# A change to a kernel

A Trainium2 kernel in raw Bass. Each change is traced through the code before it is run; then its result is given, and at the end why.

## The inputs

The reference program's inputs, by name, type and shape:

~~~text
L0_attn_x: float32 [8, 512, 128]
L0_attn_w_qkv: float32 [384, 128]
L0_attn_b_qkv: float32 [384]
L0_attn_w_out: float32 [128, 128]
L0_attn_b_out: float32 [128]
L0_ffn_w_gate: float32 [352, 128]
L0_ffn_w_up: float32 [352, 128]
L0_ffn_w_down: float32 [128, 352]
L1_attn_slope_rate: float32 [8, 1, 1]
L1_attn_qkvu_w: float32 [512, 128]
L1_attn_qkvu_b: float32 [512]
L1_attn_out_w: float32 [128, 128]
L1_attn_out_b: float32 [128]
L1_attn_theta: float32 [8, 1, 16]
L1_ffn_w_gate: float32 [352, 128]
L1_ffn_w_up: float32 [352, 128]
L1_ffn_w_down: float32 [128, 352]
L2_attn_Wq: float32 [128, 128]
L2_attn_Wk: float32 [128, 128]
L2_attn_Wv: float32 [128, 128]
L2_attn_Wo: float32 [128, 128]
L2_attn_pek: float32 [257, 8]
L2_attn_pev: float32 [257, 8]
L2_ffn_wqkv: float32 [2, 128, 1536]
L2_ffn_q_scale: float32 [2, 64]
L2_ffn_k_scale: float32 [2, 64]
L2_ffn_wo: float32 [2, 512, 128]
L2_ffn_ln_g: float32 [2, 128]
L2_ffn_ln_b: float32 [2, 128]
L2_ffn_w1: float32 [2, 128, 682]
L2_ffn_b1: float32 [2, 682]
L2_ffn_w2: float32 [2, 341, 128]
L2_ffn_b2: float32 [2, 128]
L3_attn_wq: float32 [128, 128]
L3_attn_bq: float32 [128]
L3_attn_wu: float32 [128, 128]
L3_attn_bu: float32 [128]
L3_ffn_router_w: float32 [8, 128]
L3_ffn_w1: float32 [8, 128, 512]
L3_ffn_w2: float32 [8, 512, 128]
~~~

## The kernel

This version passes the check below. Parts that the changes do not touch are left out, as marked.

~~~python
from contextlib import ExitStack
import numpy as np
import concourse.bass as bass
from concourse import mybir
F32 = mybir.dt.float32
BF16 = mybir.dt.bfloat16
I32 = mybir.dt.int32
U32 = mybir.dt.uint32
ALU = mybir.AluOpType
ACT = mybir.ActivationFunctionType
AX = mybir.AxisListType
P = 128
B, S, D = 8, 512, 128
# ... lines 14 to 16 left out
HD = D // H
SPLITS = 3
KR = 6 * HD
NEG = -1e30
LQ = 64
FF = 352
# ... lines 23 to 32 left out
        self.stack.__exit__(*a)
        if self.sems and a[0] is None:
            self.nc.clear_and_free_semaphores(self.sems)
            self.nc.all_engine_barrier()
    def sb(self, name, shape, dt=F32):
        return self.stack.enter_context(self.nc.sbuf_tensor(f"{self.stage}_{name}", shape, dt))
    def ps(self, name, shape, dt=F32):
        return self.stack.enter_context(self.nc.psum_tensor(f"{self.stage}_{name}", shape, dt))
    def sem(self, name):
        self.sems.append(self.nc.alloc_semaphore(name=f"{self.stage}_{name}"))
        return self.sems[-1]
    def block(self):
        return self.stack.enter_context(self.nc.Block())
def host_constants():
    q = np.arange(P)[:, None]
    k = np.arange(P)[None, :]
    c = {}
    c["ident"] = np.eye(P, dtype=np.float32)
    c["causal"] = np.where(k <= q, 0.0, NEG).astype(np.float32)
    pos = np.arange(S)
    hi, lo = (pos // 16) * 16.0, (pos % 16) * 1.0
    one = np.ones(S)
    c["alibi_q"] = np.stack([one, one, -hi, -lo]).astype(np.float32)
    c["alibi_k"] = np.stack([hi, lo, one, one]).astype(np.float32)
    r = q % LQ
    near = (k >= r) & (k <= r + LQ)
    c["band"] = np.stack([np.where(near & ok, 0.0, NEG) for ok in (True, (q >= LQ) | (k >= LQ))], 1).astype(np.float32)
    kk = np.arange(2 * P)[None, :] - P
    c["tril_incl"] = (q <= k).astype(np.float32)
    c["ones"] = np.ones((P, P), np.float32)
    c["tok_idx"] = np.broadcast_to(np.arange(S, dtype=np.float32), (P, S)).copy()
    c["head_blocks"] = ((np.arange(P)[:, None] // 32) == (np.arange(64)[None, :] // 16)).astype(np.float32)
# ... lines 65 to 73 stand in the diff
    sel = np.zeros((SPLITS * HD, HD), np.float32)
    for s in range(SPLITS):
        sel[s * HD:(s + 1) * HD] = np.eye(HD)
    c["part_sum"] = sel
    c["expert_idx"] = np.broadcast_to(np.arange(8, dtype=np.float32) - 8, (P, 8)).copy()
    f = np.float32
    half = np.arange(0, 64, 2, dtype=f)
    inv = (f(1.0) / (f(10000.0) ** (half / f(64)))).astype(f)
    t = np.arange(S, dtype=f)
    fr = t[:, None] * inv[None, :]
    fr = np.concatenate([fr, fr], -1).astype(f)
    base = ((half + f(0.4 * 64)) / f(1.4 * 64)).astype(f)
    power = ((t - f(S // 2)) / f(32)).astype(f)
    sc = (base[None, :] ** power[:, None]).astype(f)
    sc = np.concatenate([sc, sc], -1)
    sign = np.where(np.arange(64) < 32, -1.0, 1.0).astype(f)
    cos, sin = np.cos(fr), np.sin(fr)
    def tiles(a):
        return np.ascontiguousarray(a.astype(f).reshape(TB, P, 64).transpose(1, 0, 2))
    c["rot_qc"], c["rot_qs"] = tiles(cos * sc), tiles(sin * sc * sign)
    c["rot_kc"], c["rot_ks"] = tiles(cos / sc), tiles(sin / sc * sign)
    return c
def load_all(nc, pairs, stage):
    with Scope(nc, stage) as s:
        loaded = s.sem("loaded")
        block = s.block()
        @block.sync
        def _(sp):
            for dst, src in pairs:
                sp.dma_start(dst, src).then_inc(loaded, 16)
            sp.wait_ge(loaded, 16 * len(pairs))
def layernorm_stage(nc, stage, X, XN, XNT, ident):
# ... lines 106 to 219 left out
def softmax_heads(nc, stage, ident, qd3, kd3, out_d, mode, masks=None, extra=None, vall=None, skew=None):
    full = mode == "full"
    KX = KR + (4 if extra is not None else 0)
    def width(j):
        return S if full else (j + 1) * P
    with Scope(nc, stage) as s:
# ... lines 226 to 230 left out
        NPT = 5 if skew is not None else 4
        PTS = s.sb("PTS", [P, 2, 4, NPT, S])
# ... lines 233 to 242 left out
        scores_ready, max_ready, probs_ready = s.sem("scores_ready"), s.sem("max_ready"), s.sem("probs_ready")
        pt_ready, pt_by_dve, pt_by_act = s.sem("pt_ready"), s.sem("pt_by_dve"), s.sem("pt_by_act")
        v_read, v_ready, vr_ready = s.sem("v_read"), s.sem("v_ready"), s.sem("vr_ready")
# ... lines 246 to 273 left out
        def _(sp):
            def load(b, u, prev):
# ... lines 276 to 279 left out
                for t, src, runs in ((QS, qd3, ((0, 0, 24), (24, 0, 16), (40, 0, 8))),
                                     (KS, kd3, ((0, 0, 8), (8, 0, 8), (16, 0, 8), (24, 8, 8), (32, 8, 8), (40, 16, 8)))):
                    for r0, p0, n in runs:
                        if full:
# ... lines 284 to 310 left out
            def store_band(hd, h, visit):
                sp.wait_ge(probs_ready, 4 * (hd + 1))
# ... lines 313 to 356 left out
        def _(pool):
# ... lines 358 to 365 left out
            def quad(b, u, prev):
                qd = 4 * b + u
                if not full:
                    if not (isinstance(b, int) and qd < 2):
                        pool.wait_ge(pv_done, qd - 1)
                    pool.tensor_copy(VR[:, u % 2, :, :, 0:HD],
                                     vall[:, ds(qd, 1), :, :].rearrange("p a h (j d) -> p (a h) j d", d=HD)).then_inc(vr_ready, 1)
            if not full:
                batches(pool, quad, lambda: None)
        def q_blk(sl, h, j):
            if full:
                return QS[:, sl, :].rearrange("p (n g) -> p n g", g=4)[:, j * P:(j + 1) * P, h]
            return QS[:, sl, h * S + j * P:h * S + (j + 1) * P]
        def k_all(sl, h, j):
            if full:
# ... lines 381 to 383 left out
        def _(pe):
# ... lines 385 to 387 left out
            def turn(qd, n):
                N = 16 * qd + n
                h, j = n // 4, n % 4
                pe.wait_ge(probs_ready, N + 1)
# ... lines 392 to 396 left out
                for kb in range(width(j) // P):
                    last = pe.transpose(pt_ps[:, n % 2, kb * P:(kb + 1) * P],
                                        PR[:, n % NPR, OFF + kb * P:OFF + (kb + 1) * P], ident[:])
                last.then_inc(pt_ready, 1)
            def pv(qd, sl, kb):
                if kb == 0:
                    pe.wait_ge(pt_by_dve, 8 * (qd + 1))
                    pe.wait_ge(pt_by_act, 8 * (qd + 1))
                    pe.wait_ge(v_read if full else vr_ready, qd + 1)
# ... lines 406 to 409 left out
                q0 = 0 if full or kb == 4 else kb * P
                for h in range(4):
                    last = pe.matmul(o_ps[32 * h:32 * h + 32, q0:S], VR[:, sl, h, kb, :] if kb < 4 else skew["rel_v"][:],
                                     PTS[:, sl, h, kb, q0:S], start=(kb == 0), stop=(kb == NPT - 1), skip_group_check=True)
                if kb == NPT - 1:
# ... lines 415 to 432 left out
            def quad(b, u, prev):
# ... lines 434 to 437 left out
                if full:
                    if prev:
                        pe.wait_ge(v_read, qd)
                    for h in range(4):
                        for j in range(4):
                            c = (4 * h + j) * HD
                            last = pe.matmul(v_ps[:, c:c + HD], q_blk(sl, h, j)[0:SPLITS * HD], masks["part_sum"][:],
                                             start=True, stop=True)
                    last.then_inc(v_ready, 1)
                for n in range(16):
                    h, j = n // 4, n % 4
                    N = 16 * qd + n
                    if prev or n >= 4:
                        pe.wait_ge(probs_ready, N - 3)
# ... lines 452 to 455 left out
                    elif full:
                        last = pe.matmul(s_ps[:, n % 4, :], q_blk(sl, h, j), k_all(sl, h, j), start=True, stop=True)
                    else:
                        pe.matmul(s_ps[:, n % 4, 0:w], q_blk(sl, h, j), k_all(sl, h, j), start=True, stop=False)
                        last = pe.matmul(s_ps[:, n % 4, w - P:w], masks["ident_bf"][:], masks["causal_bf"][:],
# ... lines 461 to 480 left out
            def last():
# ... lines 482 to 486 left out
                for kb in range(NPT):
                    pv(4 * B - 1, 1, kb)
# ... lines 489 to 492 left out
        def copy_out(eng, is_act, qd, sl, n, done):
# ... lines 494 to 499 left out
            dst = PTS[:, sl, h, 0:w // P, j * P:(j + 1) * P]
# ... lines 501 to 506 left out
        def _(dve):
# ... lines 508 to 541 left out
            def copy_band(hd, sl, h):
                dve.wait_ge(band_turned, hd + 1)
                dve.tensor_copy(PTS[:, sl, h, 4, :], r_ps[:]).then_inc(band_copied, 1)
# ... lines 545 to 551 left out
        def _(act):
# ... lines 553 to 555 left out
            def quad(b, u, prev):
                sl = u % 2
                qd = 4 * b + u
                if full:
                    act.wait_ge(v_ready, qd + 1)
# ... lines 561 to 564 left out
                for n in range(16):
# ... lines 566 to 576 left out
                    act.activation(PR[:, n % NPR, OFF:OFF + w], s_ps[:, n % 4, 0:w], ACT.Exp,
                                   bias=nmax[:, n:n + 1]).then_inc(probs_ready, 1)
# ... lines 579 to 609 left out
def project_heads(nc, stage, XNT, heads, values=None, groups_apart=False):
    NH = len(heads)
    with Scope(nc, stage) as s:
        XT = s.sb("XT", [P, 2, S])
        full = s.sb("full", [P, S])
# ... lines 615 to 620 left out
        v_ready, v_read = s.sem("v_ready"), s.sem("v_read")
# ... lines 622 to 624 left out
        def _(sp):
            sp.sem_inc(parts_free, 1)
            with sp.Fori(0, B // 2) as i:
                for u in range(2):
                    b = 2 * i + u
                    sp.wait_ge(v_ready, 1 + 2 * i) if u == 0 else None
# ... lines 631 to 642 left out
        def _(pe):
            pe.sem_inc(v_ready, 1)
            with pe.Fori(0, B // 2) as i:
                for u in range(2):
# ... lines 647 to 652 left out
                    if values is not None:
# ... lines 654 to 656 left out
                        last.then_inc(v_ready, 1)
                    else:
                        pe.wait_ge(heads_ready, NH * (b + 1))
                        pe.sem_inc(v_ready, 1)
        @block.vector
        def _(dve):
            dve.sem_inc(heads_read, 1)
            with dve.Fori(0, B) as b:
                for n, (_, bias, scale, _) in enumerate(heads):
                    dve.wait_ge(heads_ready, NH * b + n + 1)
                    dst, src = full[:], h_ps[:, n, :]
                    if groups_apart:
                        dst = full[:].rearrange("p (q t g) -> p q t g", q=4, g=4)
# ... lines 670 to 676 left out
                    split_parts(dve, [parts[:, n, p, :] for p in range(SPLITS)], rest[:], full[:]).then_inc(split, 1)
                    dve.drain()
        @block.scalar
        def _(act):
            act.sem_inc(v_read, 1)
            with act.Fori(0, B) as b:
                act.wait_ge(v_ready, 2 + b)
# ... lines 684 to 688 left out
def project_out(nc, stage, X, out_d, w, bias, ones_row, full):
    with Scope(nc, stage) as s:
# ... lines 691 to 696 left out
        NLD = 2 * H if full else 2
        if full:
# ... lines 699 to 705 left out
        def _(sp):
            with sp.Fori(0, B // 2) as i:
                for u in range(2):
                    b = 2 * i + u
                    sp.wait_ge(y_ready, 1 + 2 * i) if u == 0 else None
                    for sums, t in ((False, O), (True, SUM)):
                        if full:
# ... lines 713 to 750 left out
def split_projection(nc, stage, XNT, jobs, values=None):
    NJ = len(jobs)
    N = NJ * B
    with Scope(nc, stage) as s:
# ... lines 755 to 758 left out
        v_ready, v_copied = s.sem("v_ready"), s.sem("v_copied")
# ... lines 760 to 765 left out
        def _(pe):
            for b in range(B):
# ... lines 768 to 772 left out
                if values is not None:
# ... lines 774 to 779 left out
                    last.then_inc(v_ready, 1)
        @block.scalar
        def _(act):
            for b in range(B):
# ... lines 784 to 793 left out
                if values is not None:
                    act.wait_ge(v_ready, b + 1)
# ... lines 796 to 816 left out
                sp.wait_ge(stored_too[k], ring_stored(N - 4 + k))
        @block.gpsimd
        def _(pool):
            for i in range(N):
                b = i // NJ
                pool.wait_ge(split, i + 1)
                for dst, table in jobs[i % NJ][3]:
                    for row, p in table[1::2]:
                        pool.dma_start(dst[b, row:row + HD, :].rearrange("d (h f) -> h d f", h=H), PARTS[:, i % 4, p, :]).then_inc(stored_too[i % 4], 16)
NQ = 4 * B
LEAD = 14
STEPS = 8 * NQ
def turned_attention(nc, stage, X, qd3, kd3, od, rd, w, bias, ident_bf, full, scale=1.0, vall=None, fixed=None,
                     mask=None, sel=None):
    KA = KR6 + (4 if fixed is not None else 0)
    KX = KA + MROWS
    with Scope(nc, stage) as s:
        QS, KS = s.sb("QS", [P, 2, 8 * S], BF16), s.sb("KS", [P, 2, 8 * S], BF16)
        PTS = s.sb("PTS", [P, 2, 4, TB, S])
        VR = s.sb("VR", [P, 2, 4, TB, 32])
        OS = s.sb("OS", [P, 2, S])
        O, RB = s.sb("O", [P, 2, S]), s.sb("RB", [P, 2, S])
        SC, BIAS = s.sb("SC", [P, 2, S // HD]), s.sb("BIAS", [P, 1, D])
        NM = s.sb("NM", [P, 2, TB, 2, 2])
        NMB = s.sb("NMB", [P, 2, TB, 2, 2, 2], BF16)
        MT = s.sb("MT", [8, 2, S], BF16)
        st_ps, s_ps, o_ps = s.ps("st_ps", [P, 3, S]), s.ps("s_ps", [P, 2, 2, S]), s.ps("o_ps", [P, S])
        KN = s.sb("KN", [P, 2, 8 * S], BF16) if full else KS
        loaded = [s.sem("loaded0"), s.sem("loaded1")]
        k_loaded, k_grouped = [s.sem("k_loaded0"), s.sem("k_loaded1")], s.sem("k_grouped")
        fixed_loaded, init_done = s.sem("fixed_loaded"), s.sem("init_done")
        scores_ready, max_ready, hilo = s.sem("scores_ready"), s.sem("max_ready"), s.sem("hilo")
# ... lines 849 to 855 stand in the diff
        r_loaded = [s.sem("r_loaded0"), s.sem("r_loaded1")]
        bias_loaded, biased = s.sem("bias_loaded"), s.sem("biased")
        normed, y_ready, added = s.sem("normed"), s.sem("y_ready"), s.sem("added")
        block = s.block()
        OD = H * (HD + 1) * S
        def quad_of(t, shift):
            return (t - shift) // 8 if t >= shift and (t - shift) % 8 == 0 and (t - shift) // 8 < NQ else None
        def batch_of(t, shift):
            return (t - shift) // 32 if t >= shift and (t - shift) % 32 == 0 and (t - shift) // 32 < B else None
        def max_turn(t):
            return quad_of(t, -5)
        def values_turn(t):
            return quad_of(t, 0) if full else None
        def out_turn(t):
            for i in range(2):
                if batch_of(t, 50 + 2 * i) is not None:
                    return 2 * batch_of(t, 50 + 2 * i) + i
        END = 32 * (B - 1) + 54
        ring, n = {}, 0
        for t in range(-LEAD, END):
            if t + LEAD < STEPS:
                ring["s", t + LEAD] = n
                n += 1
            for kind, k in (("m", max_turn(t)), ("v", values_turn(t)), ("y", out_turn(t))):
                if k is not None:
                    ring[kind, k] = n
                    n += 1
        users = {r: key for key, r in ring.items()}
        def freed(kind, k):
            return {"s": max_ready, "m": mt_copied, "v": vr_ready, "y": added}[kind], k + 1
        def q_cols(u, p):
            return 2 * u + p
        def cols(t, rows, buf, par, g, lo, n):
            r = t[64 * par:64 * par + rows, buf, :]
            if full and t is QS:
                return r.rearrange("p (c k) -> p c k", c=16)[:, lo // 32:(lo + n) // 32, 32 * g:32 * g + 32]
            return r[:, g * S + lo:g * S + lo + n]
        def width(j):
            return S if full else (j + 1) * P
        @block.sync
        def _(sp):
            def load(b, t, d, sem):
                for par in range(2):
                    dst = t[64 * par:64 * par + KR6, b % 2, :]
                    if full:
                        of = d[b].rearrange("r (c t) -> r c t", c=16)[:, :, 256 * par:256 * par + 256]
                        sp.dma_start(dst.rearrange("r (c t) -> r c t", c=16), of).then_inc(sem, 16)
                    else:
                        of = d[b].rearrange("r (g a t) -> r g a t", a=2, t=S)[:, :, par, :]
# ... lines 905 to 913 left out
            if fixed is not None:
                for t, src in ((QS, fixed[0]), (KS, fixed[1])):
                    for par in range(2):
                        r0 = 64 * par + KR6
# ... lines 918 to 921 left out
            for t in range(-LEAD, END):
                b = batch_of(t, 20)
                if b is not None and b + 2 < B and full:
# ... lines 925 to 927 left out
                if b is not None and b + 2 < B:
                    sp.wait_ge(st_ready, 64 * (b + 1))
                    if not full:
# ... lines 931 to 933 left out
                if T is not None:
                    sp.wait_ge(mt_copied, T + 1)
                    for par in range(2):
                        for p in range(2):
                            row, buf, g = 2 * (2 * p + par), (T // 4) % 2, q_cols(T % 4, p)
                            if full:
                                dst = QS[64 * par + KA:64 * par + KX, buf, :].rearrange("p (c k) -> p c k", c=16)[:, :, 32 * g:32 * g + 32]
                                sp.dma_start(dst, MT[row:row + 2, T % 2, :].rearrange("p (c k) -> p c k", c=16)).then_inc(mt_loaded[T % 2], 16)
                            else:
                                sp.dma_start(QS[64 * par + KA:64 * par + KX, buf, g * S:(g + 1) * S],
                                             MT[row:row + 2, T % 2, :]).then_inc(mt_loaded[T % 2], 16)
                T = quad_of(t, 9)
                if T is not None:
                    b, u = T // 4, T % 4
                    sp.wait_ge(o_copied, T + 1)
                    for h in range(4):
                        src = OS[32 * h:32 * h + HD + 1, T % 2, :]
                        if full:
# ... lines 952 to 962 left out
                        sp.wait_ge(y_ready, 2 * (b - 1))
                    sp.dma_start(SC[:, b % 2, :], bass.AP(od.tensor, od.offset + b * OD + HD * S, [[(HD + 1) * S, 16], [S // HD, HD], [1, S // HD]])
                                 ).then_inc(o_loaded[b % 2], 16)
                    sp.dma_start(O[:, b % 2, :], bass.AP(od.tensor, od.offset + b * OD, [[(HD + 1) * S, 16], [S, HD], [1, S]])
                                 ).then_inc(o_loaded[b % 2], 16)
                b = batch_of(t, 41)
                if b is not None:
                    sp.wait_ge(inverted, b + 1)
                    sp.dma_start(bass.AP(rd.tensor, rd.offset + b * 16 * S, [[S // HD, P], [1, S // HD]]), SC[:, b % 2, :]).then_inc(r_stored[b % 2], 16)
                b = batch_of(t, 44)
                if b is not None:
                    sp.wait_ge(r_stored[b % 2], 16 * (b // 2 + 1))
                    sp.dma_start(RB[:, b % 2, :], bass.AP(rd.tensor, rd.offset + b * 16 * S, [[S, 16], [0, HD], [1, S]])).then_inc(r_loaded[b % 2], 16)
        @block.gpsimd
        def _(pool):
            pool.wait_ge(bias_loaded, 16)
            pool.tensor_tensor(X[:], X[:], bass.AP(BIAS[:].tensor, BIAS[:].offset, [list(BIAS[:].ap[0]), [0, NT], [1, D]]), ALU.add).then_inc(biased, 1)
            pool.wait_ge(init_done, 1)
            def regroup(b):
                pool.wait_ge(k_loaded[b % 2], 16 * 2 * (b // 2 + 1))
                if b >= 2:
                    pool.wait_ge(st_ready, 64 * (b - 1))
                pool.tensor_copy(KS[:, b % 2, :].rearrange("p (g c t) -> p g c t", g=8, c=16),
                                 KN[:, b % 2, :].rearrange("p (c g t) -> p g c t", g=8, c=16)).then_inc(k_grouped, 1)
                pool.drain()
            if full:
                regroup(0)
                regroup(1)
            for t in range(-LEAD, END):
                T = quad_of(t, -4)
                if T is not None and not full:
                    if T >= 2:
# ... lines 995 to 1000 stand in the diff
                b = batch_of(t, 47)
                if b is not None:
                    pool.wait_ge(r_loaded[b % 2], 16 * (b // 2 + 1))
                    pool.wait_ge(o_loaded[b % 2], 16 * 2 * (b // 2 + 1))
                    pool.tensor_tensor(O[:, b % 2, :], O[:, b % 2, :], RB[:, b % 2, :], ALU.mult).then_inc(normed, 1)
                    pool.drain()
        @block.tensor
        def _(pe):
            pe.wait_ge(init_done, 1)
            if fixed is not None:
                pe.wait_ge(fixed_loaded, 16 * 4)
            def slot(kind, k):
                r = ring[kind, k]
                if r >= 2:
                    pe.wait_ge(*freed(*users[r - 2]))
                return s_ps[:, r % 2, :, :]
            def turned_scores(t):
                T, i = t // 8, t % 8
                kb, p = i // 2, i % 2
                buf, g = (T // 4) % 2, q_cols(T % 4, p)
                if i == 0:
                    pe.wait_ge(mt_loaded[T % 2], 16 * 4 * (T // 2 + 1))
                q0 = 0 if full else kb * P
                for par in range(2):
                    e = 2 * t + par
# ... lines 1026 to 1037 stand in the diff
                p, j = i // 4, i % 4
                b, g = T // 4, q_cols(T % 4, p)
                if a % 32 == 0:
                    pe.wait_ge(loaded[b % 2], 16 * 2 * (b // 2 + 1))
                    if full:
                        pe.wait_ge(k_grouped, b + 1)
                    else:
                        pe.wait_ge(k_loaded[b % 2], 16 * 2 * (b // 2 + 1))
                w = width(j)
                both = slot("s", a)
                for par in range(2):
                    out = both[:, par, :]
# ... lines 1050 to 1064 stand in the diff
                        pe.wait_ge(o_copied, T)
                q0 = 0 if full else kb * P
                for h in range(4):
                    last = pe.matmul(o_ps[32 * h:32 * h + 32, q0:S], VR[:, T % 2, h, kb, :], PTS[:, T % 2, h, kb, q0:S],
                                     start=(kb == 0), stop=(kb == TB - 1), skip_group_check=True)
                last.then_inc(pv_done, 1)
            for t in range(-LEAD, END):
                if 0 <= t < STEPS:
                    turned_scores(t)
                if t + LEAD < STEPS:
                    scores(t + LEAD)
                if t >= 3 and (t - 3) % 2 == 0 and (t - 3) // 2 < 4 * NQ:
                    attend((t - 3) // 2)
                T = max_turn(t)
                if T is not None:
                    out = slot("m", T)[:, 0, :]
                    pe.wait_ge(hilo, T + 1)
                    for j in range(TB):
                        last = pe.matmul(out[0:8, j * P:(j + 1) * P], NMB[:, T % 2, j].rearrange("p a b c -> p (a b c)"), ident_bf[:],
                                         start=True, stop=True)
                    last.then_inc(mt_ready, 1)
                T = values_turn(t)
                if T is not None:
                    out = slot("v", T)[:, 0, :]
                    for p in range(2):
                        g = q_cols(T % 4, p)
                        for j in range(TB):
                            c0 = (4 * p + j) * 2 * HD
                            last = pe.matmul(out[:, c0:c0 + 2 * HD], KS[:, (T // 4) % 2, g * S + j * P:g * S + (j + 1) * P], sel,
                                             start=True, stop=True, skip_group_check=True)
                    last.then_inc(v_ready, 1)
                y = out_turn(t)
# ... lines 1097 to 1105 left out
        def _(dve):
# ... lines 1107 to 1111 left out
            for t in range(-LEAD, END):
                a = t + LEAD
                if a < STEPS:
# ... lines 1115 to 1138 left out
        def _(act):
            act.wait_ge(init_done, 1)
            for t in range(-LEAD, END):
                if 0 <= t < STEPS:
                    T, i = t // 8, t % 8
                    kb, p = i // 2, i % 2
                    if i == 0 and T >= 2:
                        act.wait_ge(pv_done, 4 * (T - 1))
                    q0 = 0 if full else kb * P
                    for par in range(2):
                        e = 2 * t + par
                        act.wait_ge(st_ready, e + 1)
                        act.activation(PTS[:, T % 2, 2 * p + par, kb, q0:S], st_ps[:, e % 3, q0:S], ACT.Exp,
                                       scale=scale).then_inc(probs_ready, 1)
# ... lines 1153 to 1159 left out
                if T is not None:
                    act.wait_ge(v_ready, T + 1)
# ... lines 1162 to 1167 left out
                    last.then_inc(vr_ready, 1)
# ... lines 1169 to 1180 left out
def fp4(dve, x, q, sc, inv, t, m):
# ... lines 1182 to 1186 left out
    dve.tensor_scalar(sc, sc, float(np.float32(1.0) / np.float32(6.0)), 1e-12, ALU.mult, ALU.max)
# ... lines 1188 to 1203 left out
CH = [(0, P), (P, P), (2 * P, FF - 2 * P)]
def fp4_weights(nc, stage, ident, w_gate, w_up, w_down, WGU, WD):
    with Scope(nc, stage) as s:
# ... lines 1207 to 1212 left out
        rows = [(w[c0:c0 + n, :], n, D) for w in (w_gate, w_up) for c0, n in CH] + [(w_down, P, FF)]
        turns = [(i, 0, P, rows[i][1], WGU[:, (i // 3) * FF + CH[i % 3][0]:(i // 3) * FF + CH[i % 3][0] + CH[i % 3][1]])
# ... lines 1215 to 1217 left out
        def _(sp):
            for i, (src, n, w) in enumerate(rows):
                sp.dma_start(raw[0:n, i, 0:w], src).then_inc(loaded, 16)
        @block.vector
        def _(dve):
            dve.wait_ge(loaded, 16 * len(rows))
            for i, (src, n, w) in enumerate(rows):
# ... lines 1225 to 1329 left out
def linear_attention(nc, stage, X, XNT, ident, c, slope, theta, bias, out_bias, WT, WO):
    with Scope(nc, stage) as s:
# ... lines 1332 to 1356 left out
        names = ("loaded", "tables_a", "tables_b", "tables_c", "qk_ready", "silu_done", "feat_ready", "vu_ready", "vu_copied", "kt_ready",
                 "kt_copied", "st_ready", "cb_ready", "e_ready", "ed_ready", "o_ready", "ob_ready",
                 "uo_ready", "ut_ready", "ut_copied", "y_ready", "y_copied", "ms_ready", "sd_ready")
        (loaded, tables_a, tables_b, tables_c, qk_ready, silu_done, feat_ready, vu_ready, vu_copied, kt_ready, kt_copied, st_ready,
# ... lines 1361 to 1367 left out
        def _(sp):
# ... lines 1369 to 1372 left out
            for g in range(2):
                for h in range(4):
                    r = slice(32 * h, 32 * h + 32)
# ... lines 1376 to 1389 left out
        def _(dve):
# ... lines 1391 to 1414 left out
            with dve.Fori(0, B) as b:
# ... lines 1416 to 1419 left out
                dve.wait_ge(st_ready, b + 1)
# ... lines 1421 to 1482 left out
        def _(pe):
            pe.wait_ge(tables_b, 1)
            pe.sem_inc(vu_ready, 1)
            def batch(i, u):
# ... lines 1487 to 1509 left out
                last.then_inc(st_ready, 1)
                for n in range(HL):
                    if n >= 4:
                        pe.wait_ge(ed_ready, HL * b + n - 3)
                    g, r = n // 4, slice(32 * (n % 4), 32 * (n % 4) + 32)
# ... lines 1515 to 1519 left out
                for g in range(2):
                    pe.wait_ge(ed_ready, HL * b + 4 * g + 4)
                    for j in range(TB):
                        c0 = j * P + g * 64
                        pe.matmul(o_ps[:, c0:c0 + 64], QF[:, g, j * P:(j + 1) * P], CB[:, g, j, :], start=True, stop=True)
                        for h in range(4):
                            last = pe.matmul(o_ps[:, c0 + h * DL:c0 + (h + 1) * DL], ED[:, 4 * g + h, j, :],
                                             VU[:, j, g * 64 + h * DL:g * 64 + (h + 1) * DL], start=False, stop=True,
                                             skip_group_check=True)
# ... lines 1529 to 1541 left out
def relative_tables(nc, stage, ident, pek, pev, skew_base, skew_d, rel_k, rel_v):
    with Scope(nc, stage) as s:
# ... lines 1544 to 1553 left out
        def _(sp):
# ... lines 1555 to 1557 left out
            for h in range(4):
                sp.dma_start(bass.AP(skew_d.tensor, h * TB * 2 * P * P, [[2 * P, P], [2 * P * P, TB], [1, 2 * P]]),
                             bass.AP(skew_base[:].tensor, skew_base[:].offset, [list(skew_base[:].ap[0]), [0, TB], [1, 2 * P]])
# ... lines 1561 to 1592 left out
def route(nc, stage, XNT, routerT, c, COEF):
    with Scope(nc, stage) as s:
# ... lines 1595 to 1637 left out
        def _(dve):
            def step(ins):
                dve.drain()
            iota = bass.AP(c["expert_idx"][:].tensor, c["expert_idx"][:].offset, [list(c["expert_idx"][:].ap[0]), [0, NT], [1, NE]])
# ... lines 1642 to 1741 left out
def local_layer(nc, stage, X, Y, ident, c, w):
    with Scope(nc, stage) as s:
# ... lines 1744 to 1773 left out
        names = ("loaded", "weights_in", "tables_made", "zeros_made", "y_loaded", "yt_ready", "ht_ready", "qkv_ready", "raw_ready", "v_copied", "sq_ready",
                 "raw_used", "turned_ready", "rotated", "nrm_ready", "sd_ready", "qk_scaled", "qkt_ready", "qkt_copied",
                 "s_ready", "max_ready", "probs_ready", "normed", "pt_ready", "pt_act", "pt_dve", "o_ready", "o_copied",
# ... lines 1777 to 1807 left out
        def _(pe):
            pe.wait_ge(m["weights_in"], 1)
            pe.wait_ge(m["zeros_made"], 1)
            with pe.Fori(0, B) as b:
# ... lines 1812 to 1836 left out
                def scores(j):
                    if j >= 2:
                        pe.wait_ge(m["probs_ready"], TB * b + j - 1)
                    pe.wait_ge(m["qkt_copied"], 2 * (TB * b + j) + 2)
                    for par in range(2):
                        bank = s_ps[:, 2 * (j % 2) + par, :]
                        pe.matmul(bank, c["ident_bf"][:], c["band"][:, 1 if j == 0 else 0, :], start=True, stop=True)
                    for q in range(4):
                        for blk in range(2):
                            for par in range(2):
                                r = slice(64 * par, 64 * par + 64)
                                last = pe.matmul(s_ps[64 * blk:64 * blk + 64, 2 * (j % 2) + par, q * P:(q + 1) * P],
                                                 QT[r, q, j * P + LQ * blk:j * P + LQ * blk + LQ],
                                                 KT[r, q, j * P + LQ * blk:j * P + LQ * blk + P],
                                                 start=False, stop=True, skip_group_check=True)
                    last.then_inc(m["s_ready"], 1)
                def attend(j):
# ... lines 1854 to 1864 left out
                    for q in range(4):
                        for blk in range(2):
                            for par in range(2):
                                h = 2 * q + par
                                last = pe.matmul(o_ps[64 * par:64 * par + 64, q * P + LQ * blk:q * P + LQ * blk + LQ],
                                                 V[:, j, 1 - blk, 64 * h:64 * h + 64],
                                                 PT[:, 4 * par + q, LQ * blk:LQ * blk + LQ], start=True, stop=True)
# ... lines 1872 to 1905 left out
        def _(act):
            act.wait_ge(m["weights_in"], 1)
            act.wait_ge(m["zeros_made"], 1)
            with act.Fori(0, B) as b:
# ... lines 1910 to 1931 left out
                def probs(j):
# ... lines 1933 to 1938 left out
                    last.then_inc(m["probs_ready"], 1)
# ... lines 1940 to 1979 left out
        def _(dve):
# ... lines 1981 to 1989 left out
            with dve.Fori(0, B) as b:
                for j in range(TB):
                    for i in range(2):
# ... lines 1993 to 1997 left out
                        for half in range(2):
                            o, r = 32 * half, 32 - 32 * half
# ... lines 2000 to 2021 left out
                def normalize(j):
                    dve.wait_ge(m["probs_ready"], TB * b + j + 1)
# ... lines 2024 to 2032 left out
                for j in range(TB):
                    if j + 1 < TB:
                        maxima(j + 1)
                    normalize(j)
                    copies(j)
                dve.wait_ge(m["attended"], TB * (b + 1))
                dve.tensor_tensor(Y2[:].rearrange("p j f -> p (j f)"), y_ps[:], YR[:].rearrange("p j f -> p (j f)"), ALU.add).then_inc(m["y2_ready"], 1)
                dve.wait_ge(m["mean_ready"], b + 1)
                dve.tensor_tensor(CE[:], H2[:], s_ps[:, 0, :], ALU.subtract).then_inc(m["ce_ready"], 1)
                dve.wait_ge(m["var_ready"], b + 1)
                dve.tensor_scalar(VE[:], s_ps[:, 1, :], 1e-5, None, ALU.add).then_inc(m["ve_ready"], 1)
                dve.wait_ge(m["fsd_ready"], b + 1)
                dve.reciprocal(RS[:], RS[:])
                dve.drain()
                newton_rstd(dve, RS[:], VE[:], TN[:])
                dve.drain()
                dve.tensor_tensor(CE[:], CE[:], RS[:], ALU.mult)
                dve.drain()
                dve.tensor_scalar(H2N[:], CE[:], GB[:, 0:1], GB[:, 1:2], ALU.mult, ALU.add).then_inc(m["hn_ready"], 1)
                for k, (c0, n) in enumerate(LCHUNKS):
                    dve.wait_ge(m["gelu_ready"], 3 * b + k + 1)
                    dve.wait_ge(m["gu_ready"], 6 * b + 2 * k + 2)
                    dve.scalar_tensor_tensor(FH[0:n, k, :], s_ps[0:n, 2 * (k % 2) + 1, :], B1[0:n, 0, k:k + 1], GE[0:n, k % 2, :],
                                             ALU.add, ALU.mult).then_inc(m["fh_ready"], 1)
                dve.wait_ge(m["f_ready"], b + 1)
                y = Y[:, ds(TB * b, TB), :].rearrange("p j f -> p (j f)")
                if X is None:
                    dve.tensor_tensor(y, y_ps[:], Y2[:].rearrange("p j f -> p (j f)"), ALU.add).then_inc(m["y_done"], 1)
                else:
                    dve.tensor_tensor(Y2[:].rearrange("p j f -> p (j f)"), y_ps[:], Y2[:].rearrange("p j f -> p (j f)"), ALU.add).then_inc(m["y_done"], 1)
                    dve.drain()
                    x = X[:, ds(TB * b, TB), :].rearrange("p j f -> p (j f)")
# ... lines 2065 to 2071 stand in the diff
    return v.rearrange("(a p) -> a p", a=1)
def token_tiles(a):
    return a.rearrange("b (j p) f -> p (b j) f", p=P)
def fp4_layer(nc, stage, X, XN, ident, i):
    with Scope(nc, stage) as s:
        WGU, WD = s.sb("WGU", [P, 2 * FF]), s.sb("WD", [P, 3, P])
        fp4_weights(nc, f"{stage}_weights", ident, i["w_gate"], i["w_up"], i["w_down"], WGU, WD)
        fp4_ffn(nc, f"{stage}_run", X, XN, ident, WGU, WD)
def causal_attention(nc, X, XNT, ident, cst, scratch, i):
# ... lines 2081 to 2091 stand in the diff
            block = cs.block()
# ... lines 2093 to 2099 stand in the diff
                dve.drain()
        load_all(nc, [(alibi_d.rearrange("a r f -> r a f"), alibi_bf[:])], "a0_alibi")
        w = i["w_qkv"]
        transpose_weights(nc, "a0_turn", ident, [(w[n * P:(n + 1) * P], W[:, n, :]) for n in range(3)] + [(i["w_out"], W[:, 3, :])])
        qd, kd, od, rd = scratch
# ... lines 2105 to 2111 stand in the diff
        shapes = {"tok_idx": [P, S], "quarter": [P, 2], "head_blocks": [P, 64], "tril_incl": [P, P]}
        c = {k: s.sb(k, v) for k, v in shapes.items()}
        load_all(nc, [(c[k][:], cst[k]) for k in shapes], "a1_load")
        w = i["qkvu_w"]
        transpose_weights(nc, "a1_turn", ident, [(w[n * P:(n + 1) * P], WT[:, n * P:(n + 1) * P]) for n in range(4)] + [(i["out_w"], WO[:])])
        linear_attention(nc, "a1_run", X, XNT, ident, c, i["slope_rate"], i["theta"], i["qkvu_b"], i["out_b"], WT, WO[:])
def relative_attention(nc, X, XN, XNT, ident, cst, scratch, i):
    with Scope(nc, "a2") as s:
        W, far_key, rows = s.sb("W", [P, 4, P]), s.sb("far_key", [P, 1]), s.sb("rows", [1, 2, P])
        vall = XN[:].rearrange("p n (j f) -> p n j f", j=TB)
        skew_base = s.sb("skew_base", [P, 2 * P])
        rel_k, rel_v = s.sb("rel_k", [KR, P], BF16), s.sb("rel_v", [P, 32])
        skew_d = nc.dram_tensor("skew_d", (4, TB, 2 * P * P), F32).ap()
        band_d = nc.dram_tensor("band_d", (4, TB, 2 * P * P), F32).ap()
        pek, pev = i["pek"], i["pev"]
        load_all(nc, [(skew_base[:], cst["skew_base"]), (rows[0:1, 0, :], bass.AP(pev.tensor, pev.offset, [[0, 1], [0, H], [1, HD]]))]
                 + [(far_key[h * HD:(h + 1) * HD, :], pek[0:1, :].rearrange("a (p b) -> (a p) b", b=1)) for h in range(H)], "a2_load")
        with Scope(nc, "a2_ones") as cs:
            block = cs.block()
            @block.vector
            def _(dve):
                dve.memset(rows[0:1, 1, :], 1.0)
                dve.drain()
        transpose_weights(nc, "a2_turn", ident, [(i[n], W[:, k, :]) for k, n in enumerate(("Wq", "Wk", "Wv", "Wo"))])
        qd, kd, od = scratch
        relative_tables(nc, "a2_rel", ident, pek, pev, skew_base, skew_d, rel_k, rel_v)
        project_heads(nc, "a2_proj", XNT, [(W[:, 0, :], None, float(1 / np.sqrt(HD)), qd), (W[:, 1, :], far_key[:, 0:1], 1.0, kd)],
                      (W[:, 2, :], rows[0:1, 0, :], rows[0:1, 1, :], vall))
        softmax_heads(nc, "a2_soft", ident, qd, kd, od, "causal", vall=vall,
                      skew={"skew_d": skew_d, "band_d": band_d, "rel_k": rel_k, "rel_v": rel_v})
        project_out(nc, "a2_out", X, od, W[:, 3, :], None, None, False)
def local_layers(nc, X, Y, ident, cst, i):
    with Scope(nc, "f2") as s:
        band, ones = s.sb("band", [P, 2, P]), s.sb("ones", [P, P])
        rot_q, rot_k = s.sb("rot_q", [P, 2, TB, 64]), s.sb("rot_k", [P, 2, TB, 64])
        ident_bf, band_bf = s.sb("ident_bf", [P, P], BF16), s.sb("band_bf", [P, 2, 4 * P], BF16)
        load_all(nc, [(band[:], cst["band"]), (ones[:], cst["ones"]), (rot_q[:, 0], cst["rot_qc"]), (rot_q[:, 1], cst["rot_qs"]),
                      (rot_k[:, 0], cst["rot_kc"]), (rot_k[:, 1], cst["rot_ks"])], "f2_load")
        with Scope(nc, "f2_casts") as cs:
            block = cs.block()
            @block.vector
            def _(dve):
                dve.tensor_copy(ident_bf[:], ident[:])
# ... lines 2155 to 2157 left out
        c = {"ident_bf": ident_bf, "band": band_bf, "rot_q": rot_q, "rot_k": rot_k, "ones": ones}
        for layer in range(2):
            local_layer(nc, f"f2_{layer}", X if layer == 1 else None, Y, ident, c, {n: a[layer] for n, a in i.items()})
def reshaped_attention(nc, X, XNT, ident, cst, scratch, i):
    with Scope(nc, "a3") as s:
        W, bias = s.sb("W", [P, 2, P]), s.sb("bias", [P, 1])
        sel, sel_bf, ident_bf = s.sb("sel", [P, 2 * HD]), s.sb("sel_bf", [P, 2 * HD], BF16), s.sb("ident_bf", [P, P], BF16)
        load_all(nc, [(bias[:], column(i["bq"])), (sel[:], cst["sel"])], "a3_load")
        with Scope(nc, "a3_casts") as cs:
            block = cs.block()
            @block.vector
            def _(dve):
                dve.tensor_copy(sel_bf[:], sel[:])
                dve.tensor_copy(ident_bf[:], ident[:])
# ... lines 2172 to 2175 left out
        turned_attention(nc, "a3_soft", X, qd, kd, od, rd, W[:, 1, :], i["bu"], ident_bf, True,
                         scale=float(1 / np.sqrt(D)), sel=sel_bf[:])
def expert_layer(nc, X, XNT, ident, cst, i):
    with Scope(nc, "f3") as s:
        W1, W2 = s.sb("W1", [P, NE, EF]), s.sb("W2", [P, NE, EF // P, P])
        router, COEF = s.sb("router", [P, NE]), s.sb("COEF", [P, NT, NE])
        shapes = {"expert_idx": [P, NE], "ones": [P, P], "tril_incl": [P, P]}
        c = {k: s.sb(k, v) for k, v in shapes.items()}
        load_all(nc, [(c[k][:], cst[k]) for k in shapes] + [(W1[:], i["w1"].rearrange("e p f -> p e f"))]
# ... lines 2185 to 2188 left out
def network(nc, i, cst, out):
    with Scope(nc, "net") as s:
        X, XN, XNT = s.sb("X", [P, NT, P]), s.sb("XN", [P, NT, P]), s.sb("XNT", [P, B * S])
        ident = s.sb("ident", [P, P])
        scratch = (nc.dram_tensor("queries_d", (B, SPLITS * HD, H * S), BF16).ap(),
                   nc.dram_tensor("keys_d", (B, SPLITS * HD, H * S), BF16).ap(),
                   nc.dram_tensor("heads_d", (B, H, HD + 1, S), F32).ap())
        turned = (nc.dram_tensor("query_rows_d", (B, KR6, H * S), BF16).ap(),
                  nc.dram_tensor("key_rows_d", (B, KR6, H * S), BF16).ap(),
                  scratch[2], nc.dram_tensor("inverse_sums_d", (B, H, S), F32).ap())
        load_all(nc, [(X[:], token_tiles(i["L0_attn"]["x"])), (ident[:], cst["ident"])], "load")
        layernorm_stage(nc, "n0", X, XN, XNT, ident)
        causal_attention(nc, X, XNT, ident, cst, turned, i["L0_attn"])
        fp4_layer(nc, "f0", X, XN, ident, i["L0_ffn"])
        layernorm_stage(nc, "n1", X, XN, XNT, ident)
        linear_layer(nc, X, XNT, ident, cst, i["L1_attn"])
        fp4_layer(nc, "f1", X, XN, ident, i["L1_ffn"])
        layernorm_stage(nc, "n2", X, XN, XNT, ident)
        local_layers(nc, X, XN, ident, cst, i["L2_ffn"])
        relative_attention(nc, X, XN, XNT, ident, cst, scratch, i["L2_attn"])
        layernorm_stage(nc, "n3", X, XN, XNT, ident)
        reshaped_attention(nc, X, XNT, ident, cst, turned, i["L3_attn"])
        expert_layer(nc, X, XNT, ident, cst, i["L3_ffn"])
        load_all(nc, [(token_tiles(out), X[:])], "store")
# ... lines 2213 to 2218 left out
def kernel(**inputs):
# ... lines 2220 to 2224 left out
    arrays, parts, cst = {}, {}, {}
    for name in _INS:
        a = _np.ascontiguousarray(inputs[name])
        arrays[f"in_{name}"] = a
        layer, part, own = name.split("_", 2)
        parts.setdefault(f"{layer}_{part}", {})[own] = nc.dram_tensor(
            f"in_{name}", a.shape, _mybir.dt.from_np(a.dtype), kind="ExternalInput").ap()
    tables = host_constants()
    for name in CONSTANTS:
        a = tables[name]
        arrays[f"cst_{name}"] = a
        cst[name] = nc.dram_tensor(f"cst_{name}", a.shape, _mybir.dt.from_np(a.dtype), kind="ExternalInput").ap()
    out = nc.dram_tensor("out", (B, S, D), F32, kind="ExternalOutput").ap()
    network(nc, parts, cst, out)
    r = _run(nc, [arrays], core_ids=[0])
    return r.results[0]["out"]
~~~

## The check

Each version is built for the chip and then run in the instruction-level simulator with its race detector on. The run must end, and the outputs must be finite and agree with the reference within bounds. A version can fail by a data race, a semaphore race, a deadlock, NaN or inf, wrong values, a read of memory that it has not written, or a refusal by the build. The simulator fills memory that was never written with NaN and refuses most reads of bytes that still belong to an earlier tile.

## Change 1, to the kernel above

~~~diff
--- before.py
+++ after.py
@@ -65,9 +65,6 @@
     ahead = (np.arange(P) // 16 % 2 == 0).astype(np.float32)
     c["quarter"] = np.stack([ahead * np.float32(0.25), ahead * np.float32(np.pi / 2)], 1)
     c["skew_base"] = np.where(kk <= q, 0.0, NEG).astype(np.float32)
-    half = 2 * (np.arange(P) % 64)[:, None, None] + np.arange(2)[None, :, None]
-    c["mask_k"] = (np.arange(P)[None, None, :] > half).astype(np.float32)
-    c["mask_q"] = np.where(np.arange(P)[None, None, :] <= half, NEG, 0.0).astype(np.float32)
     part = np.arange(P) % 64
     first = np.isin(part // HD, (0, 3, 5))
     c["sel"] = (first[:, None] & (np.arange(P)[:, None] // 64 * HD + part[:, None] % HD == np.arange(2 * HD)[None, :])).astype(np.float32)
@@ -849,7 +846,7 @@
         mt_ready, mt_copied = s.sem("mt_ready"), s.sem("mt_copied")
         mt_loaded = [s.sem("mt_loaded0"), s.sem("mt_loaded1")]
         st_ready, probs_ready, pv_done, o_copied = s.sem("st_ready"), s.sem("probs_ready"), s.sem("pv_done"), s.sem("o_copied")
-        v_ready, vr_ready = s.sem("v_ready"), s.sem("vr_ready")
+        v_ready, vr_ready, masked = s.sem("v_ready"), s.sem("vr_ready"), s.sem("masked")
         o_stored = [s.sem("o_stored0"), s.sem("o_stored1")]
         o_loaded = [s.sem("o_loaded0"), s.sem("o_loaded1")]
         inverted, r_stored = s.sem("inverted"), [s.sem("r_stored0"), s.sem("r_stored1")]
@@ -995,6 +992,11 @@
                         pool.wait_ge(pv_done, 4 * (T - 1))
                     pool.tensor_copy(VR[:, T % 2, :, :, 0:HD], vall[:, T, :, :].rearrange("p h (j d) -> p h j d", d=HD)).then_inc(vr_ready, 1)
                     pool.drain()
+                if 0 <= t < STEPS and not full:
+                    T, kb, p = t // 8, t % 8 // 2, t % 2
+                    pool.wait_ge(probs_ready, 2 * (t + 1))
+                    own = PTS[:, T % 2, 2 * p:2 * p + 2, kb, kb * P:(kb + 1) * P]
+                    pool.affine_select(own, own, [[0, 2], [1, P]], ALU.is_ge, 0.0, base=0, channel_multiplier=-1).then_inc(masked, 1)
                 b = batch_of(t, 33)
                 if b is not None and b + 2 < B and full:
                     regroup(b + 2)
@@ -1026,12 +1028,7 @@
                     if e >= 3:
                         pe.wait_ge(probs_ready, e - 2)
                     last = pe.matmul(st_ps[:, e % 3, q0:S], cols(KS, KX, buf, par, g, kb * P, P), cols(QS, KX, buf, par, g, q0, S - q0),
-                                     start=True, stop=full, skip_group_check=True)
-                    if mask is not None:
-                        rows = slice(64 * par, 64 * par + 64)
-                        for v in range(2):
-                            last = pe.matmul(st_ps[:, e % 3, q0:q0 + P], mask[0][rows, v, :], mask[1][rows, v, :],
-                                             start=False, stop=(v == 1), skip_group_check=True)
+                                     start=True, stop=True)
                     last.then_inc(st_ready, 1)
             def scores(a):
                 T, i = a // 8, a % 8
@@ -1050,15 +1047,16 @@
                     x, y = (KS, QS) if full else (QS, KS)
                     last = pe.matmul(out[:, 0:w], cols(x, KA, b % 2, par, g, j * P, P), cols(y, KA, b % 2, par, g, 0, w),
                                      start=True, stop=full, skip_group_check=True)
-                    if mask is not None:
-                        rows = slice(64 * par, 64 * par + 64)
-                        for v in range(2):
-                            last = pe.matmul(out[:, w - P:w], mask[1][rows, v, :], mask[0][rows, v, :], start=False, stop=(v == 1),
-                                             skip_group_check=True)
+                if mask is not None:
+                    for par in range(2):
+                        last = pe.matmul(both[:, par, w - P:w], ident_bf[:], mask, start=False, stop=True, skip_group_check=True)
                 last.then_inc(scores_ready, 1)
             def attend(n):
                 T, kb = n // 4, n % 4
-                pe.wait_ge(probs_ready, 2 * (8 * T + 2 * kb + 2))
+                if full:
+                    pe.wait_ge(probs_ready, 2 * (8 * T + 2 * kb + 2))
+                else:
+                    pe.wait_ge(masked, 8 * T + 2 * kb + 2)
                 if kb == 0:
                     pe.wait_ge(vr_ready, T + 1)
                     if T >= 1:
@@ -2065,7 +2063,7 @@
                     dve.tensor_tensor(x, x, Y2[:].rearrange("p j f -> p (j f)"), ALU.add)
                     dve.drain()
 CONSTANTS = ("ident", "causal", "alibi_q", "alibi_k", "band", "tril_incl", "ones", "tok_idx", "head_blocks", "quarter",
-             "skew_base", "part_sum", "expert_idx", "mask_k", "mask_q", "sel", "rot_qc", "rot_qs", "rot_kc", "rot_ks")
+             "skew_base", "part_sum", "expert_idx", "sel", "rot_qc", "rot_qs", "rot_kc", "rot_ks")
 def column(v):
     return v.rearrange("(p a) -> p a", a=1)
 def row(v):
@@ -2081,11 +2079,11 @@
     with Scope(nc, "a0") as s:
         W, bias, rows = s.sb("W", [P, 4, P]), s.sb("bias", [P, 2]), s.sb("rows", [1, 2, P])
         vall = s.sb("vall", [P, NT, TB, 32])
-        mask, alibi = s.sb("mask", [P, 2, 2, P]), s.sb("alibi", [4, 2, S])
-        ident_bf, mask_bf, alibi_bf = s.sb("ident_bf", [P, P], BF16), s.sb("mask_bf", [P, 2, 2, P], BF16), s.sb("alibi_bf", [4, 2, S], BF16)
+        causal, alibi = s.sb("causal", [P, P]), s.sb("alibi", [4, 2, S])
+        ident_bf, causal_bf, alibi_bf = s.sb("ident_bf", [P, P], BF16), s.sb("causal_bf", [P, P], BF16), s.sb("alibi_bf", [4, 2, S], BF16)
         alibi_d = nc.dram_tensor("alibi_d", (2, 4, S), BF16).ap()
         b = i["b_qkv"]
-        load_all(nc, [(mask[:, 0], cst["mask_k"]), (mask[:, 1], cst["mask_q"]), (alibi[:, 0, :], cst["alibi_q"]), (alibi[:, 1, :], cst["alibi_k"]),
+        load_all(nc, [(causal[:], cst["causal"]), (alibi[:, 0, :], cst["alibi_q"]), (alibi[:, 1, :], cst["alibi_k"]),
                       (bias[:, 0:1], column(b[0:P])), (bias[:, 1:2], column(b[P:2 * P])),
                       (rows[0:1, 0, :], row(b[2 * P:3 * P]))], "a0_load")
         with Scope(nc, "a0_casts") as cs:
@@ -2093,7 +2091,7 @@
             @block.vector
             def _(dve):
                 dve.tensor_copy(ident_bf[:], ident[:])
-                dve.tensor_copy(mask_bf[:], mask[:])
+                dve.tensor_copy(causal_bf[:], causal[:])
                 dve.tensor_copy(alibi_bf[:], alibi[:])
                 dve.tensor_scalar(bias[:, 0:1], bias[:, 0:1], float(1 / np.sqrt(HD)), None, ALU.mult)
                 dve.memset(rows[0:1, 1, :], 1.0)
@@ -2105,7 +2103,7 @@
         split_projection(nc, "a0_proj", XNT, [(W[:, 0, :], bias[:, 0:1], float(1 / np.sqrt(HD)), ((qd, QROWS),)), (W[:, 1, :], bias[:, 1:2], 1.0, ((kd, KROWS),))],
                          (W[:, 2, :], rows[0:1, 0, :], rows[0:1, 1, :], vall))
         turned_attention(nc, "a0_soft", X, qd, kd, od, rd, W[:, 3, :], i["b_out"], ident_bf, False, vall=vall,
-                         fixed=(alibi_d[0], alibi_d[1]), mask=(mask_bf[:, 0], mask_bf[:, 1]))
+                         fixed=(alibi_d[0], alibi_d[1]), mask=causal_bf[:])
 def linear_layer(nc, X, XNT, ident, cst, i):
     with Scope(nc, "a1") as s:
         WT, WO = s.sb("WT", [P, 4 * P]), s.sb("WO", [P, P])
~~~

### Trace

1. Hunks in order.
- Constants `mask_k` and `mask_q` are dropped.
- Semaphore `masked` is added.
- Pool gets an in-place `affine_select` on PTS, only when `not full`.
- `turned_scores` loses its two mask matmuls and closes with `stop=True` (st_ps, three banks).
- `scores` replaces its mask matmuls with one `ident_bf`/`mask` matmul per `par` (two s_ps banks).
- `attend` waits on `masked` when not full.
- `CONSTANTS` is shortened.
- `causal_attention` loads `causal`, casts it to `causal_bf` [P, P] and passes `mask=causal_bf[:]`.

2. Names. `cst["causal"]` is built in `host_constants` and remains in `CONSTANTS`. `load_all` writes `causal` and waits for all its DMAs. The cast block writes `causal_bf` and drains before `turned_attention` runs. The printed `a3` call passes no mask, and `mask_k`/`mask_q` have no printed reader left. The new tables take less room: the fp32 mask was 2048 bytes per partition and `causal` is 512, while the bf16 copy goes from 1024 to 256.

3. `scores`, non-full, a=0: T=0, i=0, p=0, j=0, w=128. Each `par` writes `both[:, par, 0:128]` with start=True, stop=False. `both[:, par, :]` is 512 fp32, one bank, so the two open groups sit in different banks. The mask matmul then has start=False on columns w-P:w, where the first matmul set the bits, so it adds. The product is ident.T @ causal = causal[q,k], with q on partitions because non-full uses x=QS as stationary: 0 where k<=q, -1e30 elsewhere. At j=3, w=512 and the columns are 384:512, the diagonal block. `last.then_inc` hangs on the last of the four matmuls, and matmuls complete in order. The maxima stay causal maxima.

4. `affine_select` geometry. `own = PTS[:, T % 2, 2 * p:2 * p + 2, kb, kb * P:(kb + 1) * P]` is [P, 2, P] in SBUF and fp32, which GpSimd may reach. The predicate is 0*h + 1*q - partition >= 0, with the partition being k inside block kb: it keeps q>=k and fills 0.0 elsewhere. Blocks to the right of the diagonal are wholly kept, and `attend` starts at `q0 = kb*P`. For t=13: T=1, kb=2, p=1, so heads 2 and 3 and columns 256:384, as in the activation's `2 * p + par`. The orientation is right.

5. Does Pool wait for both writers? At t=0 it waits for probs_ready>=2, met by e=0 and e=1. At t=13 it waits for 28, at t=255 for 512. ACT increments once per e in order, so each count names its writes. `attend(0)` waits for masked>=2, the t=0 and t=1 selects covering all four heads of kb=0. For T=1, kb=2 it waits for 14, met by t=0..13. At n=127 it waits for 8*31+6+2=256, the last of 256 increments. There is a single incrementing engine, so no mixing of increments arises.

6. Can ACT overwrite PTS while Pool still masks it? For T>=2 ACT waits for pv_done>=4(T-1). Those attends passed `masked`, up to 8(T-1). At T=2 that is pv_done 4 and masked 8, all of quad 0. The buffer is protected through PE. Neighbouring selects touch different `p` or `kb` regions, so the absent drain leaves no Pool-to-Pool dependence on PTS between them. The VR copy and the O multiply touch other tensors, and the overwritten local T is reassigned before its next use in the printed loop.

7. Is there a cycle? Pool at t waits for ACT at t, which needs PE scores at t. PE `attend` at t=8T+2kb+3 needs Pool only through 8T+2kb+1, two trips earlier. The VR copy at t=8T-4 needs pv_done 4(T-1), whose last attend is at PE trip 8T-7 and needs masks through 8T-9; Pool is past those. The copy precedes that trip's select, and `attend(4T)` at 8T+3 wants vr_ready T+1. At t=47 Pool waits for the loads SP issues by trip 44, whose attends needed masks through trip 42 or earlier. The y turn at t=50 comes after. Selects end at t=255 while the loop runs to 277. No printed wait closes a cycle; some DVE and ACT lines are left out.

8. Values between the turned scores and the select. The diagonal block now reaches `ACT.Exp` unmasked. The fixed rows give alibi_q·alibi_k = 1*hi_k + 1*lo_k - hi_q - lo_q = k - q, slope 1, and `scale` is the default 1.0. The integer parts hi (multiples of 16 up to 496) and lo (up to 15) are exact in bf16. The MROWS rows carry the negated causal row maximum.

9. How large can the exponent be? For q=0 the causal row has the single key k=0, so the maximum is s(0,0)+0. In block kb=0, partition k=127, column q=0, the argument is s(0,127) - s(0,0) + 127. With content scores of a few units, already scaled by 1/sqrt(HD), this is near 127. fp32 overflows above about 88.7, so the stored probability is +inf. At k=95, q=0 the argument is near 95 and overflows too. For q=30, k=127 it is about 97 less whatever the causal maximum exceeds its diagonal score by. The same triangle corner recurs in each of the four kb blocks, each head and each batch.

10. Did the old code prevent this? The removed matmuls added mask_k times mask_q over both `v`, which gave multiples of -1e30 exactly where k>q before the exponential, so Exp gave 0. That protection is gone. The row maxima in step 3 stay causal and do not cover the masked keys.

11. Does the inf reach the output? The select is a choice with fill 0.0, not a product, and it completes before `attend`. The corner becomes 0 and the output could stay finite. However, ACT itself writes inf into PTS and Pool reads it as input. Inf on the way is a listed failure, and this one arises at the first quad's activation at t=0, whatever the schedule. The Trainium skill describes special results for Exp on infinite inputs but does not say that a finite input saturates below inf. Whether the simulator objects to an intermediate inf is the remaining doubt.

12. Weighing. Counts, orientation, accumulation and buffer reuse close on the printed waits. The finding certain on every schedule is the exponent near +127 without its mask, giving inf in PTS. Forecast: the run is expected to stop on a non-finite activation result; should intermediate inf be tolerated, the select would clean it and the version would pass.

Verdict before the run: it produces NaN or inf (chance of passing: 36 in 100).

### Result

The version produced NaN or inf.

~~~text
NonfiniteError: dt.float32@a0_soft_st_ps_set:[[1536, 128], [1, 512]]_acted has 750 nonfinite elements, 1.1444091796875%
~~~

## Trying a fix

Step 9's overflow: the message's a0_soft_st_ps bank, 128 partitions by 512, has 750 nonfinite Exp results (1.144%), near the 780 pairs with k - q >= 89. A repair must bound masked exponents; adding 64 to `causal_bf` raises the row maximum, which softmax cancels, and keeps the select.

~~~diff
--- before.py
+++ after.py
@@ -2092,5 +2092,5 @@
             def _(dve):
                 dve.tensor_copy(ident_bf[:], ident[:])
-                dve.tensor_copy(causal_bf[:], causal[:])
+                dve.tensor_scalar(causal_bf[:], causal[:], 64.0, None, ALU.add)
                 dve.tensor_copy(alibi_bf[:], alibi[:])
                 dve.tensor_scalar(bias[:, 0:1], bias[:, 0:1], float(1 / np.sqrt(HD)), None, ALU.mult)
~~~

The row maximum is now at least 64 above the causal diagonal-block maximum, so masked exponents reach about 63 plus a content difference, below 88.7. Kept probabilities near exp(-64) stay normal in fp32, and numerator and sum carry the same factor. No count, wait or allocation changes. The risks are content differences beyond about 25, and left-out inversion code that handles sums near 1.6e-28 badly. Chance of passing: 82 in 100.

The patched version passed the check.

The patched version passed, not run on a chip. It cures the overflow on the checked inputs: the added 64 keeps masked exponents under the limit before `ACT.Exp`, though it sets no bound on the content part, and the select and `masked` stay. The added 64 gives up small probabilities: kept keys more than about 23 below the row's top fall under fp32's normal range. That the maximum and the inversion take the shift rests on left-out lines; the pass does not measure content headroom or accuracy. No other printed call passes `mask`.

## Why change 1 failed

The rule comes from the message: an activation result must be finite, even where a later instruction replaces it. Before the change, the mask matmuls in `turned_scores` put -1e30 on future keys ahead of `ACT.Exp`, so the causal row maximum was enough to bound the rest.

On a chip (not run) the select would likely turn the corner into 0 before `attend`, which waits on `masked`, so harm stays open.

The trace in hindsight. The forecast was right. Step 9 decided it, with step 8's slope of 1 and step 10's removed matmuls. Recounted: `masked` 256 at n=127, `END` 278, and the attend at 8T-7 with its masks through 8T-9 all hold. The result settles the doubt of steps 11 and 12: an intermediate inf is objected to. Step 11's choice "with fill 0.0, not a product" was untested in the failing run, which stopped earlier. The patched version keeps the select and passes, but with finite inputs, so how the select treats an inf is still untested. The causal maximum of steps 3 and 8 rests on left-out DVE lines, as does part of step 7.

To carry over. When a mask moves from before an exponential to after it, bound the exponent of the masked entries, position bias included, against the maximum actually subtracted; about 88.7 is the fp32 limit, and this checker rejects an inf that a later select is meant to erase.
